# A change to a kernel

A Trainium2 kernel in raw Bass. Each change is traced through the code before it is run; then its result is given, and at the end why.

## The inputs

From the reference program:

~~~python
kernel_name = 'mk_vit_tower_d1_tok_img768_r4_1b4a77'
~~~

The reference program's inputs, by name, type and shape:

~~~text
x: float32 [32, 3, 96, 96]
L0_tok_W_repr: float32 [5, 3]
L0_tok_b_repr: float32 [5]
L0_tok_W_proj: float32 [5, 192, 256]
L0_tok_b_proj: float32 [5, 192]
L0_attn_W_qkv: float32 [2304, 192]
L0_attn_W_out: float32 [192, 768]
L0_ffn_gate_w: float32 [192, 8]
L0_ffn_gate_b: float32 [8]
L0_ffn_w1: float32 [8, 192, 768]
L0_ffn_b1: float32 [8, 768]
L0_ffn_w2: float32 [8, 768, 192]
L0_ffn_b2: float32 [8, 192]
~~~

## The kernel

This version passes the check below. Parts that the changes do not touch are left out, as marked.

~~~python
from contextlib import ExitStack
import numpy as np
import concourse.bass as bass
from concourse import mybir
ALU = mybir.AluOpType
ACT = mybir.ActivationFunctionType
AX = mybir.AxisListType
F32 = mybir.dt.float32
F32R = mybir.dt.float32r
FP16 = mybir.dt.float16
U32 = mybir.dt.uint32
I32 = mybir.dt.int32
IMAGES, CHANNELS, SIDE, PATCH = 32, 3, 96, 16
GRID = SIDE // PATCH
PER_IMAGE = GRID * GRID
TOKENS = IMAGES * PER_IMAGE
REPR, D = 5, 192
HEADS, DH = 12, 64
HD = HEADS * DH
EXPERTS, FF = 8, 768
P = 128
NB = 4
BT = TOKENS // NB
TT = 96
NT = BT // TT
KX = CHANNELS * PATCH * PATCH // P
DA, DB = 128, 64
PAIRS = HEADS // 2
GROUP = 2
GT = GROUP * PER_IMAGE
NU = BT // GT
HALF = 64
SPAN = HALF + PER_IMAGE
WIDTH = HEADS * PER_IMAGE
# ... lines 35 to 37 left out
SLOT = 128
FFT = (TOKENS + EXPERTS * (SLOT - 1)) // SLOT
MORE = FFT - EXPERTS
# ... lines 41 to 45 left out
def piece(a, i):
    if i == 2:
        return a[:, 2 * HD:3 * HD]
    return a[:, 0:2 * HD].rearrange("p (w c) -> p w c", w=2)[:, :, slice(0, 2 * P) if i == 0 else slice(2 * P, HD)]
ACC = [0, 1, 2, 3]
SIDE_BANKS, TR_BANKS, SMALL_BANK = (4, 5), (6, 7), 7
TR_BANK = TR_BANKS[0]
IDS_BANK, TOTALS_BANK, MORE_BANK, FX_BANKS, Y_BANKS = 4, 5, 6, (7, 4), (5, 6)
QK = [("q", 0), ("k", 0), ("q", 1), ("k", 1)] + [("q", c) for c in range(2, PAIRS)] + [("k", c) for c in range(2, PAIRS)]
W2_PIECES = [slice(0, 3), slice(3, 6), slice(6, EXPERTS)]
# ... lines 56 to 65 stand in the diff
    else:
        n = len(OPENING) + b * len(MIDDLE) + (FINAL if b == NB - 1 else MIDDLE).index(key)
    return n % len(ACC), n // len(ACC)
def image_runs(t):
    found, tok = [], t * TT
    while tok < (t + 1) * TT:
        image, at = divmod(tok, PER_IMAGE)
        n = min(PER_IMAGE - at, (t + 1) * TT - tok)
        found.append((tok - t * TT, n, image, at))
        tok += n
    return found
RUNS = [image_runs(t) for t in range(NT)]
RUNS_OF = [2 * sum(run[2] // GROUP == g for runs in RUNS for run in runs) for g in range(NU)]
def half_of(image, k):
    return HALF * ((image + k) % 2)
def build(nc, xT, w_proj, reps, b_proj, w_qkv, w_out, gate_w, gate_b, w1_b1, w2, b2, out):
    table = nc.dram_tensor("token_table", [TOKENS + 1, 2 * D], F32, kind="Internal").ap()
    with ExitStack() as ctx:
        def sb(name, shape, dt=F32):
            return ctx.enter_context(nc.sbuf_tensor(name, shape, dt))
        def sb_shared(*tensors):
            handles = []
            for i, (name, shape, dt) in enumerate(tensors):
                if i < len(tensors) - 1:
                    with nc.sbuf_tensor(name, shape, dt) as t:
                        handles.append(t)
                else:
                    handles.append(sb(name, shape, dt))
            return handles
        def sem(name):
            return ctx.enter_context(nc.semaphore(name))
        psum = ctx.enter_context(nc.psum_tensor("psum", [P, 8, 512], F32))
        wr_br = sb("wr_br", [P, REPR * CHANNELS + REPR])
        wr, br = wr_br[:, 0:REPR * CHANNELS], wr_br[:, REPR * CHANNELS:]
        bp = sb("bp", [REPR, D])
# ... lines 101 to 107 stand in the diff
        xnA_lo, xnB_lo2 = [late_r[:, xn_first + i * BT:xn_first + (i + 1) * BT] for i in range(2)]
        bias = sb("bias", [TT, D])
        wq_in, wq_parts = sb_shared(("wq_in", [P, 4, 3 * HD], F32), ("wq_parts", [P, 4, 3 * HD], F32R))
        wqA_hi, wqA_lo, wqB = [wq_parts[:, i, :] for i in range(3)]
        wqA_in, wqB_in = wq_in[:, 1, :], wq_in[:, 3, :]
        v_tiles = wqB_in[0:TT, :].rearrange("p (t c) -> p t c", t=NT)
        wo = sb("wo", [P, PAIRS, D])
        gwA = sb("gwA", [DA, EXPERTS])
        gwB = sb("gwB", [DB, EXPERTS])
        gate_bias = sb("gate_bias", [TT, EXPERTS])
# ... lines 118 to 121 left out
        wp_scaled = w2s[:, :, :, :].rearrange("p e c d -> p (e c d)")[:, 0:4 * REPR * D].rearrange(
            "p (c h r e) -> p c h r e", c=2, h=2, r=REPR)
        ident = sb("ident", [P, P])
        ones = sb("ones", [P, TT])
        before = sb("before", [TT, TT], FP16)
# ... lines 127 to 141 left out
        qT = sb("qT", [P, PAIRS, BT])
        kT2 = sb("kT", [P, 2, PAIRS, BT])
        kT = kT2[:, 0, :, :]
        probs = kT2[0:SPAN, 1, :, :].rearrange("p k n -> p (k n)").rearrange("p (s n) -> p s n", s=NU)
        wp = late[:, 0:2 * REPR * D].rearrange("p (h r e) -> p h r e", h=2, r=REPR)
        oT = sb("oT", [P, PAIRS, BT])
        top = sb("top", [SPAN, 2, HEADS])
        total = sb("total", [SPAN, 2, HEADS])
        share = sb("share", [SPAN, 2, HEADS])
# ... lines 151 to 193 left out
        oTf = oT[:, :, :].rearrange("p k n -> p (k n)")
        hidT = [kTf[:, 0:FF], kTf[:, FF:2 * FF]]
        w1_tile = [late[:, i * UP:(i + 1) * UP] for i in range(4)]
# ... lines 197 to 205 left out
        wq_hi_ready = sem("wq_hi_ready")
        w1_here = sem("w1_here")
        wq_split = sem("wq_split")
        wo_here = sem("wo_here")
        w2_here = sem("w2_here")
        b2_here = sem("b2_here")
        inits_out = sem("inits_out")
        full = [sem(f"acc_full{i}") for i in ACC]
        free = [sem(f"acc_free{i}") for i in ACC]
# ... lines 215 to 221 stand in the diff
        ln_stats = sem("ln_stats")
        ln_rstd = sem("ln_rstd")
        xn_ready = sem("xn_ready")
        xn_hi_ready = sem("xn_hi_ready")
        xnB_ready = sem("xnB_ready")
        rows_ready = sem("rows_ready")
        shift_ready = sem("shift_ready")
        hres_ready = sem("hres_ready")
        onehot_ready = sem("onehot_ready")
# ... lines 231 to 240 left out
        consts_ready = sem("consts_ready")
# ... lines 242 to 251 left out
        def acc(bank):
            return psum[:, ACC[bank], :]
        def taken(eng, slot):
            bank, before_it = slot
            eng.wait_ge(free[bank], before_it + 1)
        def all_taken(eng, keys, b, opening=False, following=None):
            last = {}
            for key in keys:
                last[product(key, b, opening)[0]] = product(key, b, opening)
            for bank, slot in last.items():
                if following is None or bank != following[0]:
                    taken(eng, slot)
        def complete(eng, slot):
            bank, before_it = slot
            eng.wait_ge(full[bank], before_it + 1)
        def passed(name, eng):
            eng.sem_inc(waited[name], 1)
        block = ctx.enter_context(nc.Block())
        @block.sync
        def _(sp):
            sp.sem_inc(rows_sent, 16)
            sp.dma_start(wr_br[:, :], reps).then_inc(wp_here[0], 16)
            for i in range(2):
                sp.dma_start(wp[:, i, :, :], w_proj[:, i, :, :]).then_inc(wp_here[i], 16)
            sp.dma_start(xb[:, :, :], xT[0]).then_inc(x_here, 16)
            sp.dma_start(bp[:, :], b_proj).then_inc(br_here, 16)
            for i in range(WQ_PIECES):
                sp.dma_start(piece(wqA_in, i), piece(w_qkv[0:DA, :], i)).then_inc(wq_here[i], 16)
                sp.dma_start(piece(wqB_in[0:DB, :], i), piece(w_qkv[DA:D, :], i)).then_inc(wq_here[i], 16)
            sp.dma_start(wo[:, :, :], w_out).then_inc(wo_here, 16)
            sp.dma_start(gwA[:, :], gate_w[0:DA, :]).then_inc(wo_here, 16)
            sp.dma_start(gwB[0:DB, :], gate_w[DA:D, :]).then_inc(wo_here, 16)
            sp.dma_start(gate_bias[:, :], gate_b.partition_broadcast(TT)).then_inc(wo_here, 16)
            sp.wait_ge(consts_ready, 1)
            sp.dma_start(table[SPARE_ROW:SPARE_ROW + 1, :], zeros[:, :]).then_inc(inits_out, 16)
            def load_x(b):
                sp.wait_ge(xn_ready, NT * b)
                sp.dma_start(xb[:, :, :], xT[b]).then_inc(x_here, 16)
            load_x(1)
# ... lines 291 to 304 stand in the diff
                sp.dma_start(table[b * BT:(b + 1) * BT, :].rearrange("(t p) d -> p t d", p=TT),
                             rows[:, :, :]).then_inc(rows_sent, 16)
            place_values(0)
            for b in range(NB - 1):
                if b + 2 < NB:
                    load_x(b + 2)
                send_rows(b)
                if b == 0:
                    sp.wait_ge(weff_ready[1], 1)
                e = W2_PIECES[b]
                sp.dma_start(w2s[:, e, :, :], w2[:, e, :, :]).then_inc(w2_here, 16)
                place_values(b + 1)
        @block.tensor
        def _(pe):
            def into(slot):
                bank, before_it = slot
                pe.wait_ge(free[bank], before_it)
                return acc(bank)
            def tokens(t, slot):
                dst = into(slot)
                for k in range(KX):
                    mm = pe.matmul(dst[0:TT, 0:D], xb[:, k, t * TT:(t + 1) * TT], weff[:, k // 2, k % 2, :],
                                   start=(k == 0), stop=(k == KX - 1))
                mm.then_inc(full[slot[0]], 1)
            def turn_xn(t, slot, ready, src, col):
                dst = into(slot)
                pe.wait_ge(*ready)
                pe.transpose(dst[0:DA, 0:TT], src[:, t, col:col + DA], ident[0:TT, 0:TT])
                pe.transpose(dst[0:DB, TT:2 * TT], src[:, t, col + DA:col + D],
                             ident[0:TT, 0:TT]).then_inc(full[slot[0]], 1)
            def split_product(dst, parts):
                for i, (lhsT, rhs) in enumerate(parts):
                    mm = pe.matmul(dst, lhsT, rhs, start=(i == 0), stop=(i == len(parts) - 1))
                return mm
            def heads(which, c, slot):
                dst = into(slot)
                col = (0 if which == "q" else HD) + c * P
                cs = slice(col, col + P)
                split_product(dst[:, 0:BT], [
                    (wqA_hi[:, cs], xnA_hi), (wqA_hi[:, cs], xnA_lo), (wqA_lo[:, cs], xnA_hi),
                    (wqB[:, cs], xnB), (wqB[:, cs], xnB_lo2)]).then_inc(full[slot[0]], 1)
            def values(t, f, slot):
                dst = into(slot)
                col = 2 * HD + f * (HD // 2)
                cs, toks = slice(col, col + HD // 2), slice(t * TT, (t + 1) * TT)
                split_product(dst[0:TT, 0:HD // 2], [
                    (xnA_hi[:, toks], wqA_hi[:, cs]), (xnA_lo[:, toks], wqA_hi[:, cs]),
                    (xnA_hi[:, toks], wqA_lo[:, cs]), (xnB[:, toks], wqB[:, cs]),
                    (xnB_lo2[:, toks], wqB[:, cs])]).then_inc(full[slot[0]], 1)
            def scores(g, b):
                pe.wait_ge(sc_free, NU * b + g + 1)
                for c in range(PAIRS):
                    for i in range(GROUP):
                        t0 = g * GT + i * PER_IMAGE
                        for k in range(2):
                            heads_ = slice(DH * k, DH * (k + 1))
                            mm = pe.matmul(psum[HALF * i:HALF * i + PER_IMAGE, SIDE_BANKS[k],
                                                c * PER_IMAGE:(c + 1) * PER_IMAGE],
                                           qT[heads_, c, t0:t0 + PER_IMAGE], kT[heads_, c, t0:t0 + PER_IMAGE],
                                           start=True, stop=True)
                mm.then_inc(sc_full, 1)
            def turn_probs(g, b):
                pe.wait_ge(probs_ready, NU * b + g + 1)
                pe.wait_ge(tr_free, NU * b + g + 1)
                if g == 0:
                    pe.wait_ge(small_free, 2 * b + 1)
                for c in range(PAIRS):
                    to = slice(c * PER_IMAGE, (c + 1) * PER_IMAGE)
                    for k in range(2):
# ... lines 374 to 402 stand in the diff
                if c1 == PAIRS:
                    mm.then_inc(full[slot[0]], 1)
            def gate_bank(b, t):
                return TOTALS_BANK if b == NB - 1 and t == NT - 1 else SMALL_BANK
            def gate(b, t0=0, t1=NT):
                if t0 == 0:
                    pe.wait_ge(small_free, 2 * b + 1)
                for t in range(t0, t1):
                    dst = psum[0:TT, gate_bank(b, t), t * EXPERTS:(t + 1) * EXPERTS]
                    taken(pe, product(("gt", t), b))
                    pe.matmul(dst, xrA[:, t * TT:(t + 1) * TT], gwA[:, :], start=True, stop=False)
                    mm = pe.matmul(dst, xrB[:, t * TT:(t + 1) * TT], gwB[:, :], start=False, stop=True)
                if t1 > 1:
                    mm.then_inc(gate_full, 1)
            def ranks(b):
                pe.wait_ge(small_free, 2 * b + 2)
                if b == NB - 1:
                    pe.matmul(psum[0:TT, SMALL_BANK, 0:NT * EXPERTS], ident[0:TT, 0:TT],
                              filled[:, :].unsqueeze(1).to_broadcast([TT, NT, EXPERTS]), start=True, stop=False)
                pe.wait_ge(onehot_ready, b + 1)
                dst, tiles = psum[0:TT, SMALL_BANK, :], [onehots[:, b * NT + t, :] for t in range(NT)]
                for t in range(NT):
                    col = t * EXPERTS
                    for e in range(t):
                        pe.matmul(dst[:, col:col + EXPERTS], all1[:, :], tiles[e], start=(e == 0 and b < NB - 1),
                                  stop=False)
                    mm = pe.matmul(dst[:, col:col + EXPERTS], before[:, :], tiles[t], start=(t == 0 and b < NB - 1),
                                   stop=(b < NB - 1 or t == NT - 1))
                if b == NB - 1:
                    mm.then_inc(small_full, 1)
                    dst = psum[0:TT, TOTALS_BANK, :]
                col = NT * EXPERTS
                for t in range(NT):
                    mm = pe.matmul(dst[:, col:col + EXPERTS], all1[:, :], tiles[t],
                                   start=(t == 0), stop=(t == NT - 1))
                mm.then_inc(totals_full if b == NB - 1 else small_full, 1)
            def first_lists(t0, t1):
                for i in range(t0, t1):
                    known = i < (NB - 1) * NT
                    mm = pe.matmul(psum[:, IDS_BANK, 0:EXPERTS],
# ... lines 443 to 445 left out
                if t1 == NB * NT:
                    mm.then_inc(ids_full, 1)
            def keep_clock(n, bank):
                for _ in range(n):
                    pe.transpose(psum[:, bank, 0:P], ident[:, :], ident[:, :])
            pe.wait_ge(ident_ready, 1)
            keep_clock(14, ACC[3])
            slot = product(("bias",), 0, opening=True)
            dst = into(slot)
            for i in range(2):
                pe.wait_ge(wp_here[i], 32 if i == 0 else 16)
                for r in range(REPR):
                    pe.matmul(dst[0:TT, 0:D], br[:, r:r + 1].to_broadcast([P, TT]), wp[:, i, r, :],
                              start=(r == 0 and i == 0), stop=False)
            pe.wait_ge(br_here, 16)
            pe.matmul(dst[0:TT, 0:D], ones[0:REPR, :], bp[:, :], start=False, stop=True).then_inc(full[slot[0]], 1)
            pe.wait_ge(x_here, 16)
            pe.wait_ge(sc_free, 1)
            keep_clock(4, TR_BANK)
            taken(pe, product(("bias",), 0, opening=True))
            for t in range(NT):
                pe.matmul(into(product(("tok", t), 0, opening=True))[0:TT, 0:D], ident[0:TT, 0:TT], bias[:, :],
                          start=True, stop=False)
            for c in (0, 2, 1):
                pe.wait_ge(weff_ready[c], 1)
                for t in range(NT):
                    slot = product(("tok", t), 0, opening=True)
                    for i in range(2):
                        mm = pe.matmul(acc(slot[0])[0:TT, 0:D], xb[:, 2 * c + i, t * TT:(t + 1) * TT],
                                       weff[:, c, i, :], start=False, stop=(c == 1 and i == 1))
                    if c == 1:
                        mm.then_inc(full[slot[0]], 1)
            for t, turns in enumerate((10, 0, 6)):
                keep_clock(turns, TR_BANK)
                turn_xn(t, product(("xt", t), 0, opening=True), (xn_ready, t + 1), xn, 0)
            keep_clock(10, TR_BANK)
# ... lines 482 to 484 left out
            all_taken(pe, [("xt", t) for t in range(NT)], 0, opening=True)
            for n, key in enumerate(QK):
# ... lines 487 to 491 left out
            pe.matmul(psum[0:TT, SMALL_BANK, 0:EXPERTS], ones[:, :], gwA[:, :], start=True, stop=False)
            pe.matmul(psum[0:TT, SMALL_BANK, 0:EXPERTS], ones[0:DB, :], gwB[:, :], start=False,
                      stop=True).then_inc(sums_full, 1)
            def values_and_scores(b, slot_of):
# ... lines 496 to 500 left out
                scores(0, b + 1)
                values(0, 1, slot_of(0, 1))
                if b + 1 < NB - 1:
                    values(1, 0, slot_of(1, 0))
                    scores(1, b + 1)
                    values(1, 1, slot_of(1, 1))
                    if b >= 0:
                        ranks(b)
                    scores(2, b + 1)
                    values(2, 0, slot_of(2, 0))
                    values(2, 1, slot_of(2, 1))
                    turn_probs(0, b + 1)
                    scores(3, b + 1)
                else:
                    scores(1, b + 1)
                    values(1, 0, slot_of(1, 0))
                    scores(2, b + 1)
# ... lines 518 to 525 stand in the diff
                    project(t, product(("o", t), b), b)
                def turn_rows(t):
                    turn_xn(t, product(("gt", t), b), (free[product(("o", t), b)[0]], product(("o", t), b)[1] + 1), rows, 0)
                def products(*keys):
                    for key in keys:
                        heads(*key, product(key, b))
                def attend_next(g):
                    turn_probs(g + 1, b)
# ... lines 534 to 543 stand in the diff
                    attend(2, b)
                    project(0, product(("o", 0), b), b, PAIRS // 2, PAIRS)
                    attend(3, b)
                    project_to(1)
                    turn_rows(0)
                    project_to(2)
                    turn_rows(1)
                    gate(b, 0, 1)
                    first_lists(0, (NB - 1) * NT)
                    turn_rows(2)
                    gate(b, 1, 2)
                    gate(b, 2)
                    keep_clock(10, TR_BANK)
                    ranks(b)
                    return
                def turn_tokens(t):
                    turn_xn(t, product(("xt", t), b), (xn_ready, NT * b + NT + t + 1), xn, 0)
# ... lines 561 to 567 stand in the diff
                tokens(2, product(("tok", 2), b))
                turn_tokens(0)
                attend_next(2)
                turn_tokens(1)
                project_to(0)
                attend(3, b)
                turn_tokens(2)
                project_to(1)
                all_taken(pe, [("xt", t) for t in range(NT)], b)
                pe.wait_ge(xnB_ready, NT * b + 2 * NT)
# ... lines 578 to 592 left out
            keep_clock(6, TR_BANK)
# ... lines 594 to 597 left out
            keep_clock(39, TR_BANK)
            def more_lists():
                pe.wait_ge(in_tile_ready, 1)
                for i in range(NB * NT):
                    mm = pe.matmul(psum[:, MORE_BANK, 0:MORE], at_slot[:, i, :], in_tile[:, i, :],
                                   start=(i == 0), stop=(i == NB * NT - 1))
                mm.then_inc(ids_full, 1)
            def turn_x(j):
                dst = psum[:, FX_BANKS[j % 2], :]
                pe.wait_ge(xg_here[j % 4], 16 * (j // 4 + 1))
                pe.wait_ge(fx_ready, j)
                pe.transpose(dst[0:DA, 0:SLOT], xg[j % 4][:, D:D + DA], ident[:, :])
                pe.transpose(dst[0:DB, SLOT:2 * SLOT], xg[j % 4][:, D + DA:2 * D], ident[:, :]).then_inc(fxt_full, 1)
            def up(j, between=None):
# ... lines 612 to 615 left out
                for c in range(FCH):
                    at = c // 2 * P
                    pe.matmul(psum[:, 2 * p2 + c % 2, at:at + SLOT], w[:, c * P:(c + 1) * P], fxA[p2],
# ... lines 619 to 621 left out
                for c in range(FCH):
                    at, half = c // 2 * P, slice(DB * (c % 2), DB * (c % 2 + 1))
                    mm = pe.matmul(psum[:, 2 * p2 + c % 2, at:at + SLOT], w[half, FF + at:FF + at + P],
                                   fxB[p2][half, :], start=False, stop=(c >= FCH - 2))
                mm.then_inc(up_full, 1)
            def down(j):
# ... lines 628 to 638 left out
                for c in range(FCH):
                    if c % 2 == 0:
                        pe.wait_ge(hid_ready, FCH // 2 * j + c // 2 + 1)
                    mm = pe.matmul(psum[:, Y_BANKS[j % 2], 0:D], hidT[j % 2][:, c * P:(c + 1) * P],
                                   w[:, :, c, :], start=(c == 0), stop=(c == FCH - 1))
                mm.then_inc(down_full, 1)
            turn_x(0)
            keep_clock(6, TR_BANK)
            turn_x(1)
            up(0, more_lists)
            for j in range(FFT):
                if j + 1 < FFT:
                    up(j + 1)
                if j + 2 < FFT:
                    turn_x(j + 2)
                down(j)
# ... lines 655 to 661 stand in the diff
            act.wait_ge(wp_here[1], 16)
            for c in (2, 1):
                for r in range(REPR):
                    s = r * CHANNELS + c
                    ins = act.activation(wp_scaled[:, c - 1, :, r, :], wp[:, :, r, :], ACT.Identity,
                                         scale=wr[:, s:s + 1])
                    if r >= REPR - 2:
                        ins.then_inc(scaled, 1)
                if c == 2:
                    slot = product(("bias",), 0, opening=True)
                    complete(act, slot)
                    act.copy(bias[:, :], acc(slot[0])[0:TT, 0:D]).then_inc(free[slot[0]], 1)
            def round_wqA(i):
                act.wait_ge(wq_here[i], 32)
                act.copy(piece(wqA_hi, i), piece(wqA_in, i)).then_inc(wq_hi_ready, 1)
            def round_wqB(i):
                act.wait_ge(wq_here[i], 32)
                act.copy(piece(wqB[0:DB, :], i), piece(wqB_in[0:DB, :], i)).then_inc(wq_hi_ready, 1)
# ... lines 680 to 682 left out
            for t in range(NT):
                slot = product(("tok", t), 0, opening=True)
                complete(act, slot)
                act.wait_ge(ln_stats, t + 1)
                act.copy(h[:, t, :], acc(slot[0])[0:TT, 0:D]).then_inc(free[slot[0]], 1)
            def take_xn_hi(t, slot, n_before):
                complete(act, slot)
                src = acc(slot[0])
                toks = slice(t * TT, (t + 1) * TT)
                act.copy(xnA_hi[:, toks], src[:, 0:TT])
                act.copy(xnB[0:DB, toks], src[0:DB, TT:2 * TT]).then_inc(xn_hi_ready, 1)
                act.wait_ge(xn_hi_ready, n_before + 1)
                act.copy(xnB[DB:2 * DB, toks], xnB[0:DB, toks]).then_inc(xnB_ready, 1)
            def take_q(c, slot):
                complete(act, slot)
                act.copy(qT[:, c, :], acc(slot[0])[:, 0:BT]).then_inc(free[slot[0]], 1)
            def take_k(c, slot):
                complete(act, slot)
                act.copy(kT[:, c, :], acc(slot[0])[:, 0:BT]).then_inc(free[slot[0]], 1)
            def exponentials(g, b):
                act.wait_ge(sc_free, NU * b + g + 2)
                act.activation(probs[:, g, :], probs[:, g, :], ACT.Exp, scale=LOGIT_SCALE).then_inc(exp_ready, 1)
            def take(w, c, slot):
                (take_q if w == "q" else take_k)(c, slot)
            def take_v(t, f, slot):
                complete(act, slot)
                cp = act.copy(v_tiles[:, t, f * (HD // 2):(f + 1) * (HD // 2)], acc(slot[0])[0:TT, 0:HD // 2])
                cp.then_inc(free[slot[0]], 1)
                taken(act, slot)
# ... lines 712 to 724 stand in the diff
                take(*key, product(key, 0, opening=True))
                if n == 3:
                    round_wqA(2)
                if n == 5:
                    round_wqB(2)
            def take_values(b, slot_of):
                take_v(0, 0, slot_of(0, 0))
                take_v(0, 1, slot_of(0, 1))
                exponentials(0, b + 1)
# ... lines 734 to 736 left out
                    exponentials(1, b + 1)
                    take_v(2, 0, slot_of(2, 0))
                    take_v(2, 1, slot_of(2, 1))
                    exponentials(2, b + 1)
                    take_probs(0, b + 1)
                    exponentials(3, b + 1)
                else:
                    exponentials(1, b + 1)
                    take_v(1, 1, slot_of(1, 1))
# ... lines 746 to 751 stand in the diff
                    slot = product(("gt", t), b)
                    complete(act, slot)
                    act.copy(xrA[:, t * TT:(t + 1) * TT], acc(slot[0])[:, 0:TT])
                    act.copy(xrB[0:DB, t * TT:(t + 1) * TT],
                             acc(slot[0])[0:DB, TT:2 * TT]).then_inc(free[slot[0]], 1)
                def heads(*keys):
                    for key in keys:
                        take(*key, product(key, b))
# ... lines 760 to 767 stand in the diff
                    take_attended(2, b)
                    take_attended(3, b)
                    take_rows(0)
                    take_rows(1)
                    take_rows(2)
                    for t0, t1 in ((0, 2), (2, NT)):
                        if t1 == NT:
                            act.wait_ge(shift_ready, 1)
                            act.activation(rows[:, t0, D:2 * D], rows[:, t0, 0:D], ACT.Identity, bias=shift[:, :],
# ... lines 777 to 782 left out
                take_attended(0, b)
                for g in (1, 2):
                    take_probs(g + 1, b)
                    take_attended(g, b)
                    take_xn_hi(g - 1, product(("xt", g - 1), b), NT * b + NT + g - 1)
                take_attended(3, b)
                take_xn_hi(2, product(("xt", 2), b), NT * b + NT + 2)
# ... lines 790 to 801 left out
            def take_w1(j):
# ... lines 803 to 807 left out
                act.copy(w1_of(j), w1s[:, bass.ds(e, 1), :].rearrange("p o f -> p (o f)")).then_inc(w1_ready, 1)
            def gelu(j):
                p2 = j % 2
                act.wait_ge(up_full, j + 1)
                for c in range(FCH):
                    ge = act.activation(hidT[p2][:, c * P:(c + 1) * P],
                                        psum[:, 2 * p2 + c % 2, c // 2 * P:(c // 2 + 1) * P], ACT.Gelu,
# ... lines 815 to 822 left out
        def _(dve):
            steps = [0]
            def own(ins):
                ins.then_inc(dve_step, 1)
                steps[0] += 1
                dve.wait_ge(dve_step, steps[0])
            def layernorm_stats(src, kind, t):
                own(dve.bn_stats(stats[:, kind, t, :], src))
                passed("dve", dve)
                dve.bn_aggr(mv[:, kind, t, :], stats[:, kind, t, :]).then_inc(ln_stats, 1)
            def layernorm(dst, src, kind, t, n_before):
                dve.wait_ge(ln_rstd, n_before + 1)
                return dve.tensor_scalar(dst, src, mv[:, kind, t, 0:1], rstd[:, kind, t:t + 1],
                                         ALU.subtract, ALU.mult)
            def take_tokens(t, slot):
                complete(dve, slot)
                dve.tensor_tensor(h[:, t, :], acc(slot[0])[0:TT, 0:D], bias[:, :], ALU.add).then_inc(free[slot[0]], 1)
                taken(dve, slot)
                layernorm_stats(h[:, t, :], 0, t)
            def take_xn_lo(t, slot, n_before):
                dve.wait_ge(xn_hi_ready, n_before + 1)
                src = acc(slot[0])
                toks = slice(t * TT, (t + 1) * TT)
                dve.tensor_tensor(xnA_lo[:, toks], src[:, 0:TT], xnA_hi[:, toks], ALU.subtract)
                dve.tensor_tensor(xnB_lo[:, toks], src[0:DB, TT:2 * TT], xnB[0:DB, toks],
                                  ALU.subtract).then_inc(free[slot[0]], 1)
# ... lines 849 to 858 left out
            def soften(g, b):
                dve.wait_ge(sc_full, NU * b + g + 1)
                sc = psum[0:SPAN, SIDE_BANKS[0]:SIDE_BANKS[1] + 1, 0:WIDTH // 2].rearrange("p k (c n) -> p k c n", c=PAIRS)
                most = over_sides(top[:, g % 2, :])
                own(dve.tensor_reduce(most, sc, AX.X, ALU.max))
                dve.tensor_tensor(probs[:, g, :].rearrange("p (k c n) -> p k c n", k=2, c=PAIRS), sc,
                                  most.unsqueeze(3).to_broadcast([SPAN, 2, PAIRS, PER_IMAGE]),
                                  ALU.subtract).then_inc(sc_free, 1)
            def normalise(g, b):
                dve.wait_ge(exp_ready, NU * b + g + 1)
                ex = probs[:, g, :].rearrange("p (h n) -> p h n", h=HEADS)
                own(dve.tensor_reduce(total[:, g % 2, :], ex, AX.X, ALU.add))
                own(dve.reciprocal(share[:, g % 2, :], total[:, g % 2, :]))
                dve.tensor_tensor(ex, ex, share[:, g % 2, :].unsqueeze(2).to_broadcast([SPAN, HEADS, PER_IMAGE]),
                                  ALU.mult).then_inc(probs_ready, 1)
            dve.sem_inc(rows_ready, 1)
            dve.sem_inc(fx_ready, 1)
            dve.sem_inc(y_ready, 1)
            dve.memset(xnB_lo2[DB:2 * DB, :].bitcast(F32), 0.0)
            dve.memset(psum[:, SIDE_BANKS[0]:TR_BANKS[1] + 1, 0:WIDTH // 2], 0.0).then_inc(sc_free, 1)
            dve.wait_ge(wp_here[0], 32)
            dve.wait_ge(wp_here[1], 16)
            for r in range(REPR):
# ... lines 882 to 884 left out
                else:
                    ins = dve.scalar_tensor_tensor(weff[:, 0, :, :], wp[:, :, r, :], wr[:, s:s + 1],
                                                   weff[:, 0, :, :], ALU.mult, ALU.add)
                    if r < REPR - 1:
# ... lines 889 to 891 left out
            for n, c in enumerate((2, 1)):
# ... lines 893 to 900 left out
            for t in range(NT):
                slot = product(("tok", t), 0, opening=True)
                complete(dve, slot)
                own(dve.bn_stats(stats[:, 0, t, :], acc(slot[0])[0:TT, 0:D]))
                own(dve.bn_aggr(mv[:, 0, t, :], stats[:, 0, t, :]))
                dve.tensor_scalar(veps[:, 0, t:t + 1], mv[:, 0, t, 1:2], EPS, None, ALU.add).then_inc(ln_stats, 1)
            taken(dve, product(("bias",), 0, opening=True))
            for t in range(NT):
                taken(dve, product(("tok", t), 0, opening=True))
                layernorm(xn[:, t, :], h[:, t, :], 0, t, t).then_inc(xn_ready, 1)
            for t in range(NT):
                take_xn_lo(t, product(("xt", t), 0, opening=True), t)
# ... lines 913 to 915 left out
            dve.wait_ge(consts_ready, 1)
# ... lines 917 to 920 left out
            def take_ranks(b):
                dve.wait_ge(small_full, b + 1)
                own(dve.tensor_copy(ranked[:, :], psum[0:TT, SMALL_BANK, 0:(NT + 1) * EXPERTS]))
                dve.sem_inc(small_free, 1)
# ... lines 925 to 938 left out
            own(dve.tensor_scalar(minus_sum[:, :], psum[0:TT, SMALL_BANK, 0:EXPERTS], -1.0, None, ALU.mult))
            dve.sem_inc(small_free, 1)
            soften_all(0)
            def body(b, last):
                lns = NT + b * 2 * NT
                after = lns + (0 if last else NT)
                def take_o(t):
                    slot = product(("o", t), b)
                    complete(dve, slot)
                    dve.tensor_tensor(rows[:, t, 0:D], acc(slot[0])[0:TT, 0:D], hres[:, t, :],
                                      ALU.add).then_inc(free[slot[0]], 1)
                    taken(dve, slot)
# ... lines 951 to 953 left out
                def centre_logits(t, n_gates):
# ... lines 955 to 957 left out
                    return dve.scalar_tensor_tensor(lg[:, t, :], minus_sum[:, :], mv[:, 1, t, 0:1],
                                                    psum[0:TT, bank, t * EXPERTS:(t + 1) * EXPERTS], ALU.mult, ALU.add)
# ... lines 960 to 969 left out
                def choose_experts(ins):
# ... lines 971 to 979 left out
                    dve.sem_inc(onehot_ready, 1)
                def rank_tokens(b):
                    tiles = slice(b * NT, (b + 1) * NT)
# ... lines 983 to 988 left out
                    else:
                        dve.wait_ge(small_full, b + 1)
                        own(dve.tensor_tensor(place[:, :, :], psum[0:TT, SMALL_BANK, 0:NT * EXPERTS].rearrange(
                            "p (t e) -> p t e", t=NT), onehots[:, tiles, :], ALU.mult))
                    own(dve.tensor_reduce(rank[:, :], place[:, :, :], AX.X, ALU.add))
                def slots_at(dst, slots):
                    for t in range(NT):
                        ins = dve.tensor_scalar(dst[:, t, :], iota[:, :], slots[:, t:t + 1], left[:, t:t + 1],
                                                ALU.is_equal, ALU.mult)
                    return ins
                def tiles_of_tokens(b):
                    tiles = slice(b * NT, (b + 1) * NT)
# ... lines 1001 to 1006 left out
                def place_tokens(b):
                    tiles = slice(b * NT, (b + 1) * NT)
                    rank_tokens(b)
                    tiles_of_tokens(b)
                    dve.scalar_tensor_tensor(in_first[:, tiles, :], nth[:, tiles].unsqueeze(2).to_broadcast([TT, NT, EXPERTS]),
                                             0.0, onehots[:, tiles, :], ALU.is_equal, ALU.mult)
                    own(slots_at(at_slot[:, tiles, :], slot_f))
                    own(dve.tensor_scalar(left[:, :], left[:, :], -float(BT), None, ALU.add))
                if last:
                    normalise(3, b)
                    place_tokens(b - 1)
# ... lines 1018 to 1027 left out
                    dve.sem_inc(small_free, 1)
# ... lines 1029 to 1039 left out
                    dve.tensor_scalar(ids[:, 0:EXPERTS], psum[:, IDS_BANK, 0:EXPERTS], -1.0, float(TOKENS), ALU.mult,
# ... lines 1041 to 1043 left out
                    own(dve.tensor_tensor(filled[:, :], psum[0:TT, TOTALS_BANK, NT * EXPERTS:(NT + 1) * EXPERTS],
                                          filled[:, :], ALU.add))
                    return
                dve.wait_ge(hres_ready, b + 1)
                take_tokens(0, product(("tok", 0), b))
                normalise(2, b)
                normalise(3, b)
                take_tokens(1, product(("tok", 1), b))
                dve.wait_ge(rows_sent, 16 * b + 16)
                layernorm(xn[:, 0, :], h[:, 0, :], 0, 0, lns).then_inc(xn_ready, 1)
                layernorm(xn[:, 1, :], h[:, 1, :], 0, 1, lns + 1).then_inc(xn_ready, 1)
                take_tokens(2, product(("tok", 2), b))
# ... lines 1056 to 1068 stand in the diff
                own(ins)
                dve.sem_inc(small_free, 1)
                for t in range(NT):
                    ins = scale_logits(t)
                choose_experts(ins)
                soften_all(b + 1)
            for b in range(NB):
                body(b, b == NB - 1)
            own(dve.tensor_tensor(steps9[:, :, :], filled[:, :].unsqueeze(2).to_broadcast([TT, EXPERTS, FULL - 1]),
                                  bounds[:, 1:FULL].unsqueeze(1).to_broadcast([TT, EXPERTS, FULL - 1]), ALU.is_gt))
# ... lines 1079 to 1093 left out
            def take_x(j):
                src = psum[:, FX_BANKS[j % 2], :]
                dve.wait_ge(fxt_full, j + 1)
                dve.tensor_copy(fxA[j % 2], src[0:DA, 0:SLOT])
                for k in range(2):
                    cp = dve.tensor_copy(fxB[j % 2][k * DB:(k + 1) * DB, :], src[0:DB, SLOT:2 * SLOT])
                cp.then_inc(fx_ready, 1)
# ... lines 1101 to 1108 left out
            def finish(j):
# ... lines 1110 to 1112 left out
                dve.tensor_tensor(yo[j % 4], psum[:, Y_BANKS[j % 2], 0:D], res[j % 4], ALU.add).then_inc(y_ready, 1)
# ... lines 1114 to 1117 left out
            dve.tensor_scalar(ids[:, EXPERTS:FFT], psum[:, MORE_BANK, 0:MORE], -1.0, float(TOKENS), ALU.mult,
# ... lines 1119 to 1122 left out
                finish(j)
        @block.gpsimd
        def _(pool):
            pools = [0]
            def own(ins):
                ins.then_inc(pool_step, 1)
                pools[0] += 1
                pool.wait_ge(pool_step, pools[0])
            pool.sem_inc(yo_free, 4)
            pool.memset(ones[:, :], 1.0)
# ... lines 1133 to 1138 stand in the diff
            pool.memset(zeros[:, :], 0.0)
            pool.memset(ids[:, :], 0)
            pool.iota(iota_i[:, :], pattern=[[1, SLOT]], base=0, channel_multiplier=0)
            own(pool.iota(left_i[:, :], pattern=[[-TT, NT]], base=TOKENS, channel_multiplier=-1))
            pool.affine_select(out=before[:, :], in_=before[:, :], compare_op=ALU.is_gt, fill=0.0, base=0,
                               pattern=[[1, TT]], channel_multiplier=-1).then_inc(consts_ready, 1)
            def inverse_std(kind, t, n_before, n_own):
                pool.wait_ge(ln_stats, n_before + 1)
                passed("pool", pool)
# ... lines 1148 to 1193 left out
            for j in range(FFT):
# ... lines 1195 to 1200 left out
                if j >= 2:
                    pool.wait_ge(out_sent[(j - 2) % 4], 16 * ((j - 2) // 4 + 1))
                    pool.sem_inc(yo_free, 1)
            for j in (FFT - 2, FFT - 1):
                pool.wait_ge(out_sent[j % 4], 16 * (j // 4 + 1))
def kernel(x, L0_tok_W_repr, L0_tok_b_repr, L0_tok_W_proj, L0_tok_b_proj, L0_attn_W_qkv, L0_attn_W_out,
# ... lines 1207 to 1209 left out
    half = PATCH // 2
    per = IMAGES // NB
    arrays = {
        "xT": np.asarray(x).reshape(NB, per, CHANNELS, GRID, 2, half, GRID, PATCH)
        .transpose(0, 5, 7, 2, 4, 1, 3, 6).reshape(NB, P, KX, BT),
        "w_proj": np.asarray(L0_tok_W_proj).reshape(REPR, D, 2, P).transpose(3, 2, 0, 1),
        "reps": np.tile(np.r_[np.asarray(L0_tok_W_repr).reshape(-1), np.asarray(L0_tok_b_repr)], (P, 1)),
        "b_proj": np.asarray(L0_tok_b_proj),
        "w_qkv": np.concatenate([np.asarray(L0_attn_W_qkv)[:2 * HD],
                                 np.asarray(L0_attn_W_qkv)[2 * HD:].reshape(PAIRS, 2, DH, D).transpose(1, 0, 2, 3)
                                 .reshape(HD, D)]).T,
        "w_out": np.asarray(L0_attn_W_out).T.reshape(PAIRS, P, D).transpose(1, 0, 2),
# ... lines 1222 to 1239 left out
    return r.results[0]["out"].reshape(IMAGES, PER_IMAGE, D)
~~~

## The check

Each version is built for the chip and then run in the instruction-level simulator with its race detector on. The run must end, and the outputs must be finite and agree with the reference within bounds. A version can fail by a data race, a semaphore race, a deadlock, NaN or inf, wrong values, a read of memory that it has not written, or a refusal by the build. The simulator fills memory that was never written with NaN and refuses most reads of bytes that still belong to an earlier tile.

## Change 1, to the kernel above

~~~diff
--- before.py
+++ after.py
@@ -56,10 +56,11 @@
 QK_FIRST = 4
 VALUES = [("v", t, f) for t in range(NT) for f in range(2)]
 OPENING = [("bias",)] + [("tok", t) for t in range(NT)] + [("xt", t) for t in range(NT)] + QK + VALUES
-MIDDLE = ([("tok", t) for t in range(NT)] + [("xt", 0), ("xt", 1), ("o", 0), ("xt", 2), ("o", 1)]
+MIDDLE = ([("tok", 0), ("at", 0), ("tok", 1), ("at", 1), ("tok", 2), ("xt", 0), ("at", 2), ("xt", 1), ("o", 0),
+           ("at", 3), ("xt", 2), ("o", 1)]
           + QK[0:2] + [("gt", 0)] + QK[2:3] + [("o", 2)] + QK[3:5] + [("gt", 1)] + QK[5:8] + [("gt", 2)] + QK[8:]
           + VALUES)
-FINAL = [("o", 0), ("o", 1), ("gt", 0), ("o", 2), ("gt", 1), ("gt", 2)]
+FINAL = [("at", 0), ("at", 1), ("o", 0), ("at", 2), ("at", 3), ("o", 1), ("gt", 0), ("o", 2), ("gt", 1), ("gt", 2)]
 def product(key, b, opening=False):
     if opening:
         n = OPENING.index(key)
@@ -101,7 +102,8 @@
         late_r, late = sb_shared(("late_r", [P, EXPERTS * FF], F32R), ("late", [P, EXPERTS * FF], F32))
         v_cols, p_cols = NU * HD, 2 * WIDTH
         v = late[:, 0:v_cols].rearrange("p (i c) -> p i c", i=NU * GROUP)
-        probsT = late[0:SPAN, v_cols:v_cols + p_cols].rearrange("p (s n) -> p s n", s=2)
+        probsT_next = sb("probsT_next", [SPAN, GROUP * WIDTH])
+        probsT = [late[0:SPAN, v_cols:v_cols + p_cols], probsT_next[:, :]]
         w_first = v_cols + p_cols
         weff = late[:, w_first:w_first + 2 * CHANNELS * D].rearrange("p (c h e) -> p c h e", c=CHANNELS, h=2)
         xn_first = w_first + 2 * CHANNELS * D
@@ -215,7 +217,6 @@
         v_ready, v_here = sem("v_ready"), [sem(f"v_here{g}") for g in range(NU)]
         sc_full, sc_free = sem("sc_full"), sem("sc_free")
         tr_full, tr_free = sem("tr_full"), sem("tr_free")
-        av_full, av_free = sem("av_full"), sem("av_free")
         small_full, small_free = sem("small_full"), sem("small_free")
         exp_ready = sem("exp_ready")
         probs_ready = sem("probs_ready")
@@ -291,14 +292,15 @@
             sp.dma_start(w1s[:, :, :], w1_b1).then_inc(w1_here, 16)
             sp.dma_start(b2s[:, :, :], b2.partition_broadcast(P)).then_inc(b2_here, 16)
             def place_values(b):
-                sp.wait_ge(av_full, NU * b)
+                for g in range(NU if b > 0 else 0):
+                    complete(sp, product(("at", g), b - 1))
                 for t in range(NT):
                     for k in range(2):
                         sp.wait_ge(v_ready, 2 * (NT * b + t) + k + 1)
                         cols = slice(k * (HD // 2), (k + 1) * (HD // 2))
                         for at, n, image, key in RUNS[t]:
                             to = half_of(image, k) + key
-                            sp.dma_start(v[to:to + n, image, :],
+                            sp.dma_start(v[to:to + n, image // GROUP * GROUP + k, :],
                                          v_tiles[at:at + n, t, cols]).then_inc(v_here[image // GROUP], 16)
             def send_rows(b):
                 sp.wait_ge(rows_ready, NT * b + NT + 1)
@@ -374,29 +376,25 @@
                         cols = slice((k * PAIRS + c) * PER_IMAGE, (k * PAIRS + c + 1) * PER_IMAGE)
                         for i in range(GROUP):
                             image, half = slice(HALF * i, HALF * i + PER_IMAGE), half_of(i, k)
-                            mm = pe.matmul(psum[half:half + PER_IMAGE, TR_BANKS[i], to], probs[image, g, cols],
+                            mm = pe.matmul(psum[half:half + PER_IMAGE, TR_BANKS[k], to], probs[image, g, cols],
                                            ident[image, image], start=True, stop=True)
                 mm.then_inc(tr_full, 1)
             def attend(g, b):
+                slot = product(("at", g), b)
+                dst = into(slot)
                 pe.wait_ge(tr_free, NU * b + g + 2)
-                pe.wait_ge(av_free, NU * b + g + 1)
                 pe.wait_ge(v_here[g], 16 * RUNS_OF[g] * (b + 1))
                 for c in range(PAIRS):
                     for k in range(2):
-                        for i in range(GROUP):
-                            keys = slice(half_of(i, k), half_of(i, k) + PER_IMAGE)
-                            at, j = (PAIRS + c) * PER_IMAGE, i * PAIRS + c
-                            mm = pe.matmul(psum[DH * k:DH * (k + 1), SIDE_BANKS[i], at:at + PER_IMAGE],
-                                           v[keys, GROUP * g + i, c * DH:(c + 1) * DH],
-                                           probsT[keys, g % 2, j * PER_IMAGE:(j + 1) * PER_IMAGE],
-                                           start=True, stop=True)
-                mm.then_inc(av_full, 1)
-            def into_bank(slot):
-                into(slot)
-                return ACC[slot[0]]
+                        at = (2 * c + k) * GT
+                        mm = pe.matmul(dst[DH * k:DH * (k + 1), c * GT:(c + 1) * GT],
+                                       v[0:SPAN, GROUP * g + k, c * DH:(c + 1) * DH],
+                                       probsT[g % 2][:, at:at + GT], start=True, stop=True)
+                mm.then_inc(full[slot[0]], 1)
             def project(t, slot, b, c0=0, c1=PAIRS):
                 dst = into(slot) if c0 == 0 else acc(slot[0])
-                pe.wait_ge(av_free, NU * b + (TT * (t + 1) - 1) // GT + 2)
+                for g in range(TT * t // GT, (TT * (t + 1) - 1) // GT + 1):
+                    taken(pe, product(("at", g), b))
                 for c in range(c0, c1):
                     mm = pe.matmul(dst[0:TT, 0:D], oT[:, c, t * TT:(t + 1) * TT], wo[:, c, :],
                                    start=(c == 0), stop=(c == PAIRS - 1))
@@ -518,8 +516,8 @@
                     ranks(b)
                     values(1, 1, slot_of(1, 1))
                     turn_probs(0, b + 1)
+                    scores(3, b + 1)
                     values(2, 0, slot_of(2, 0))
-                    scores(3, b + 1)
             values_and_scores(-1, lambda t, f: product(("v", t, f), 0, opening=True))
             def body(b, last):
                 def project_to(t):
@@ -534,10 +532,8 @@
                     attend(g, b)
                 if last:
                     turn_probs(1, b)
+                    attend(0, b)
                     values(2, 1, product(("v", 2, 1), b - 1))
-                    pe.wait_ge(sc_free, NU * b + 5)
-                    attend(0, b)
-                    keep_clock(3, into_bank(product(("o", 0), b)))
                     attend_next(1)
                     turn_probs(3, b)
                     project(0, product(("o", 0), b), b, 0, PAIRS // 2)
@@ -561,7 +557,6 @@
                 pe.wait_ge(x_here, 16 * b + 32)
                 tokens(0, product(("tok", 0), b))
                 turn_probs(1, b)
-                pe.wait_ge(sc_free, NU * b + 5)
                 attend(0, b)
                 tokens(1, product(("tok", 1), b))
                 attend_next(1)
@@ -655,7 +650,6 @@
         @block.scalar
         def _(act):
             act.sem_inc(tr_free, 1)
-            act.sem_inc(av_free, 1)
             act.wait_ge(ident_ready, 1)
             act.activation(scratch[:, :], ident[0:TT, 0:1], ACT.Identity)
             act.wait_ge(wp_here[0], 32)
@@ -712,13 +706,17 @@
                 act.sem_inc(v_ready, 1)
             def take_probs(g, b):
                 act.wait_ge(tr_full, NU * b + g + 1)
-                act.copy(probsT[:, g % 2, :].rearrange("p (i n) -> p i n", i=GROUP),
-                         psum[0:SPAN, TR_BANKS[0]:TR_BANKS[1] + 1, 0:WIDTH // 2]).then_inc(tr_free, 1)
+                for n, blocks in enumerate((slice(0, 4, 3), slice(1, 3))):
+                    keys = slice(HALF * n, HALF * n + PER_IMAGE)
+                    dst = probsT[g % 2][keys, :].rearrange("p (c m n) -> p m c n", c=PAIRS, m=2 * GROUP)
+                    src = psum[keys, TR_BANKS[0]:TR_BANKS[1] + 1, 0:WIDTH // 2]
+                    cp = act.copy(dst[:, blocks, :, :], src.rearrange("p k (c n) -> p k c n", c=PAIRS))
+                cp.then_inc(tr_free, 1)
             def take_attended(g, b):
-                act.wait_ge(av_full, NU * b + g + 1)
-                src = psum[:, SIDE_BANKS[0]:SIDE_BANKS[1] + 1, WIDTH // 2:WIDTH]
-                act.copy(oT[:, :, g * GT:(g + 1) * GT].rearrange("p c (i n) -> p i c n", i=GROUP),
-                         src.rearrange("p i (c n) -> p i c n", c=PAIRS)).then_inc(av_free, 1)
+                slot = product(("at", g), b)
+                complete(act, slot)
+                act.copy(oT[:, :, g * GT:(g + 1) * GT],
+                         acc(slot[0])[:, 0:WIDTH].rearrange("p (c n) -> p c n", c=PAIRS)).then_inc(free[slot[0]], 1)
             for t in range(NT):
                 take_xn_hi(t, product(("xt", t), 0, opening=True), t)
             for n, key in enumerate(QK):
@@ -746,6 +744,7 @@
                     take_probs(0, b + 1)
                     exponentials(2, b + 1)
                     take_v(2, 0, slot_of(2, 0))
+            act.wait_ge(consts_ready, 1)
             take_values(-1, lambda t, f: product(("v", t, f), 0, opening=True))
             def body(b, last):
                 def take_rows(t):
@@ -760,8 +759,8 @@
                 if last:
                     take_probs(1, b)
                     exponentials(3, b)
+                    take_attended(0, b)
                     take_v(2, 1, product(("v", 2, 1), b - 1))
-                    take_attended(0, b)
                     take_probs(2, b)
                     take_attended(1, b)
                     take_probs(3, b)
@@ -1056,13 +1055,13 @@
                 layernorm(xn[:, 2, :], h[:, 2, :], 0, 2, lns + 2).then_inc(xn_ready, 1)
                 take_xn_lo(0, product(("xt", 0), b), NT * b + NT)
                 take_xn_lo(1, product(("xt", 1), b), NT * b + NT + 1)
-                if b > 0:
-                    place_tokens(b - 1)
                 take_o(0)
                 take_xn_lo(2, product(("xt", 2), b), NT * b + NT + 2)
                 finish_row(0)
                 for t in range(1, NT):
                     take_o(t)
+                    if b > 0 and t == NT - 1:
+                        place_tokens(b - 1)
                     finish_row(t)
                 for t in range(NT):
                     ins = centre_logits(t, b + 1)
@@ -1133,6 +1132,9 @@
             own(pool.memset(ident[:, :], 0.0))
             pool.affine_select(out=ident[:, :], in_=ident[:, :], compare_op=ALU.not_equal, fill=1.0, base=0,
                                pattern=[[-1, P]], channel_multiplier=1).then_inc(ident_ready, 1)
+            for blocks in probsT:
+                own(pool.memset(blocks, 0.0))
+            own(pool.memset(late[HALF // 2:HALF, 2 * REPR * D:v_cols], 0.0))
             pool.memset(before[:, :], 1.0)
             pool.memset(all1[:, :], 1.0)
             pool.memset(minus_half[:, :], -0.5)
~~~

### Trace

1. The hunks, in order.
 - MIDDLE and FINAL gain ("at", g) keys, so four accumulator banks carry attention output.
 - probsT becomes two [100, 864] areas: one in `late`, and a new buffer `probsT_next` (3456 bytes per partition).
 - av_full and av_free go.
 - SP waits full[] of each at-slot, and v is placed by (group, k) instead of by image.
 - turn_probs picks its bank by k.
 - attend contracts over 100 rows into an ACC bank, and project waits on at-slots.
 - scores(3) moves before values(2, 0); attend(0) moves before values(2, 1) in the last body; two sc_free waits and a keep_clock go.
 - take_probs becomes two copies, and take_attended reads one ACC bank.
 - ACT waits consts_ready.
 - place_tokens moves after take_o(2).
 - Pool zeroes both probsT areas and `late[32:64, 1920:3072]`.

2. Slot numbering. OPENING has 1+3+3+12+6 = 25 entries and MIDDLE has 34. For b=0: tok0 25 (bank 1), at0 26 (2), tok1 27 (3), at1 28 (0), tok2 29 (1), xt0 30 (2), at2 31 (3), xt1 32 (0), o0 33 (1), at3 34 (2), xt2 35 (3), o1 36 (0). PE issues tokens(0), attend(0), tokens(1), attend(1), tokens(2), turn_tokens(0), attend(2), turn_tokens(1), project_to(0), attend(3), turn_tokens(2), project_to(1). The orders agree.

3. Can the middle body block? tok2 needs bank 1 from take_tokens(0), and xt0 needs bank 2 from take_attended(0). at2 needs bank 3 from take_tokens(1), which DVE reaches after normalise(2) and normalise(3); neither needs at2. at3 needs bank 2 from take_xn_lo(0), which needs take_xn_hi(0); ACT runs that after take_attended(1). xt2 needs bank 3 from take_attended(2), and o1 needs bank 0 from take_xn_lo(1). Every releaser depends only on products issued earlier, so no cycle appears.

4. The last body, b=3. v21 of b=2 is 126 (bank 2); at0 127 (3), at1 128 (0), o0 129 (1), at2 130 (2), at3 131 (3), o1 132 (0), gt0 133 (1), o2 134 (2), gt1 135 (3), gt2 136 (0). attend(0) is issued before values(2, 1). Bank 3's earlier user is 123, v(1, 0), which is early in ACT's sequence. attend(0) also needs v_here[0]: images 0 and 1 are tokens 0..71, all in tile 0, and SP issues those runs before it waits for tile 2. ACT takes at0 and then v21, which matches PE. at2 needs bank 2 from take_v(2, 1), which precedes it. at3 needs at0 taken, and o1 needs at1 taken. The order holds.

5. Is the arithmetic layout right? turn_probs puts (image i, k) at partition 64*((i+k)%2) of bank 6+k. For rows 0..35, k=0 is image 0 and k=1 is image 1. The columns are read by attend as `(2 * c + k) * GT`, so m = 2k+i: m=0 and m=3, which is `slice(0, 4, 3)`. For rows 64..99, k=0 is image 1 (m=1) and k=1 is image 0 (m=2), which is `slice(1, 3)`. Both sides are [36, 2, 6, 36]. v at slot 2g+k holds image i at that same half. Zero blocks cancel the other image. The output has 6*72 = 432 columns, under 512, and oT receives (c, 72) with images in order.

6. Are rows 36..63 finite? attend reads v[0:100]. Columns 0..1919 were filled on all 128 partitions by the wp loads, and 1920..3071 on rows 32..63 by the new memset. In probsT, both full areas are zeroed, and the copies only touch rows 0..35 and 64..99. Finite weights times zero add nothing. Rows 32..35 of v are written later by DMA, and SP waits `consts_ready` before that. ACT's copies follow `act.wait_ge(consts_ready, 1)`, and PE comes after ACT through tr_free. The Pool memsets are `own`, so they are finished. This closes both the unwritten-read question and the Pool race.

7. Does a probsT area get overwritten under a reader? take_probs(2) reuses area 0 after take_attended(0), whose full[] comes from attend(0)'s last matmul; matmuls complete in order. take_probs(3) follows take_attended(1), and take_probs(0, b+1) follows take_attended(2, b). tr_free sits on the second copy; ScalarE is strict FIFO, and the count g+2 covers both.

8. v overwritten early? `complete(sp, product(("at", g), b - 1))` for all four g runs before the DMAs. full[] may have moved on by then, but only upward under a >= wait. v_tiles reuse is still held because the attended products require v_here.

9. Removed av_free waits. project(0) waits at0 and at1 (0//72 to 95//72); project(1) waits 1 and 2; project(2) waits 2 and 3. These cover its oT columns.

10. Removed `sc_free, NU * b + 5`. It guarded banks 4 and 5, which attend no longer writes. In the last body first_lists writes bank 4; soften(3)'s read must be over. turn_probs(3) waits for probs_ready of normalise(3), which needs exp_ready, which needs that sc_free. Closed. Banks 6 and 7 are released by attend(3)'s tr_free wait before keep_clock and gate.

11. Could turn_probs now collide? Bank 6+k takes row tiles 0 and 64, in different column halves; each bank × quadrant sees only one row tile. The Trainium skill reports the measured collision for one bank × quadrant, yet also quotes the vendor that different row tiles may not access one bank together. The old attend wrote SIDE_BANKS[i] from both row halves at different column halves, the same arrangement, so the check tolerates it. New attend uses rows 0..99 throughout.

12. scores(3) earlier needs soften(2), whose own wait is for scores(2); DVE's normalise(0) and take_ranks before it need scores(0) and ranks, which PE also issues before scores(3). In that branch ACT's exponentials(2) precedes take_v(2, 0) and itself waits only for soften(2). No cycle follows.

13. place_tokens(b-1) now runs after take_o(2) but before choose_experts(b) and the next take_ranks, so `ranked` and `left` are unchanged for it. The stats order to Pool is the same. The bodies of rank_tokens and finish_row are partly left out.

14. Operands. ScalarE reads PSUM and writes fp32 SBUF from partitions 0 and 64; the matmul takes K=100, M=64, N=72, with output at partition 0 or 64. All legal. The SBUF total cannot be formed from the printed lines, and 3456 extra bytes per partition stay a small open risk.

15. Weighing: no fault follows from the printed lines. The riskiest new access is the 100-row read of v and probsT through the gap rows, closed by the Pool memsets before `consts_ready` together with the wp loads. The forecast is that the version passes, with space and the left-out lines as the remaining doubt.

Verdict before the run: it passes the check (chance of passing: 80 in 100).

### Result

The version passed the check.

## Why change 1 passed

A near version failed with a data race:

~~~text
RaceCondition: Serialization hazard (Pool instruction with Q7 core 2 writing SBUF partitions 32-47 then Pool instruction with Q7 core 0 writing SBUF partitions 32-47): the earlier instruction is Pool instruction #10 and engine Pool is only synchronized with Pool instructions through #6 when the current instruction issues; two Q7 cores both reading, or both writing, the same 16 SBUF partitions at the same time can corrupt data and hang the Pool engine (seen on trn2 hardware). Make the Pool engine wait for the earlier instruction's completion before it issues the current one.
Earlier instruction:
[cut]
~~~

From that version to this one:

~~~diff
--- before.py
+++ after.py
@@ -1134,6 +1134,6 @@
                                pattern=[[-1, P]], channel_multiplier=1).then_inc(ident_ready, 1)
             for blocks in probsT:
-                pool.memset(blocks, 0.0)
-            pool.memset(late[HALF // 2:HALF, 2 * REPR * D:v_cols], 0.0)
+                own(pool.memset(blocks, 0.0))
+            own(pool.memset(late[HALF // 2:HALF, 2 * REPR * D:v_cols], 0.0))
             pool.memset(before[:, :], 1.0)
             pool.memset(all1[:, :], 1.0)
~~~

The riskiest place is the run of Pool memsets. The two in `for blocks in probsT:` start at partition 0 and cover `SPAN` = 100 partitions, so core 2 writes partitions 32-47. The next clears `late[HALF // 2:HALF, ...]`, which starts at partition 32, so core 0 writes partitions 32-47. The bytes are disjoint; the cores meet on the same 16 partitions.

In the near version these memsets had no wait. Its message names core 2 and then core 0 writing 32-47, with Pool synchronized only through #6 when the earlier instruction is #10. Core 0 on 32-47 means a start at partition 32, which among the three changed memsets is only the `late` one; core 2 on 32-47 means a start at partition 0, so the earlier is a `probsT` memset. Which of the two is not printed, since the instruction listing is cut; the second is the likely one. Here `own(...)` adds `pool.wait_ge(pool_step, pools[0])` before the next issue. The `own` on the `late` memset likewise separates it from `pool.memset(before[:, :], 1.0)`, which starts at partition 0 again; no message shows that pair. The deciding rule on two writes comes from the message. The Trainium skill's GPSIMD reference adds that consecutive Pool instructions are not a barrier between Q7 cores.

The 100-row matmul reads finite gap rows: the wp loads and the `late` memset cover v, and memsets cover both `probsT` areas. The memsets finish before `consts_ready`; the wp loads are held by the `wp_here` waits instead.

On a chip. No chip run of this version is shown, and a pass in the simulator leaves that open.

The trace in hindsight. The forecast was right, but its reasons do not spell out the risk that the near version exposed. Step 6 decided the pass on the gap rows and recounts correctly: 1920 columns from wp, then 1920 to 3071 from the memset. It took from `own` that the memsets "are finished" and that this closes "the Pool race", but it did not say which race or compare start partitions 0 and 32 between neighbouring Pool writes. Step 11's "so the check tolerates it" was inferred from the old arrangement; the pass now supports it for the simulator only. Step 13 rested partly on left-out lines, and step 14 left the SBUF total open; the result settles that space suffices and that no checked fault lies in those lines.

To carry over. When a change adds consecutive Pool memsets with different start partitions, map each Q7 core to its partitions from each operand's start and require a completion wait wherever different cores write the same 16 partitions, even if the bytes differ.
